# Cross-attention row-max path: move the transposed maxima to the other PSUM pair and reorder the TensorE step around it

A Trainium2 kernel in raw Bass, reviewed for correctness before it was run.

## The reference

~~~python
import numpy as np
import jax
import jax.numpy as jnp
def _softmax(x, axis=-1):
    return jax.nn.softmax(x, axis=axis)
def _gelu(x):
    return jax.nn.gelu(x, approximate=True)
def _silu(x):
    return jax.nn.silu(x)
def _sigmoid(x):
    return jax.nn.sigmoid(x)
def _layernorm(x, axis=-1, eps=1e-05):
    m = jnp.mean(x, axis=axis, keepdims=True)
    v = jnp.var(x, axis=axis, keepdims=True)
    return (x - m) / jnp.sqrt(v + eps)
def _scatter_add(tgt, idx, src, axis=0):
    return tgt.at[idx].add(src)
def _segment_sum(src, seg, n):
    return jax.ops.segment_sum(src, seg, n)
kernel_name = 'mk_decoder_postln_d1_seqx_r4_b3bbca'
def setup_inputs(seed: int=0):
    np.random.seed(seed)
    _w = jnp.asarray
    def _rec_inputs():
        import jax
        import jax.numpy as jnp
        _rk = jax.random.key(seed)
        x = 7.22e-05 + 1 * jax.random.normal(jax.random.fold_in(_rk, 1), (32, 128, 512), jnp.float32)
        _lenS = 128 - jax.random.randint(jax.random.fold_in(_rk, 7), (32,), 0, max(1, 128 // 4) + 1, jnp.int32)
        _lenS2 = 128 - jax.random.randint(jax.random.fold_in(_rk, 8), (32,), 0, max(1, 128 // 4) + 1, jnp.int32)
        _ctx_2048P = jax.random.normal(jax.random.fold_in(_rk, 11), (32, 16, 512), jnp.float32)
        _ctx_2048c = jax.random.dirichlet(jax.random.fold_in(_rk, 511), 0.3 * jnp.ones((16,), jnp.float32), (32, 128))
        _ctx_2048t = jnp.einsum('bsk,bkd->bsd', _ctx_2048c, _ctx_2048P)
        _ctx_2048t = _ctx_2048t * jax.lax.rsqrt(jnp.mean(jnp.square(_ctx_2048t)) + 1e-12) * 0.953939
        ctx_2048 = 4.13588e-05 + 0.999923 * (_ctx_2048t + 0.3 * jax.random.normal(jax.random.fold_in(_rk, 611), (32, 128, 512), jnp.float32))
        return (x, ctx_2048)
    x, ctx_2048 = _rec_inputs()
    def _L0_attn_setup():
        import jax, jax.numpy as jnp
        import numpy as np
        D_MODEL = 512
        N_HEADS = 16
        HEAD_DIM = D_MODEL // N_HEADS
        ROPE_THETA = 10000.0
        BATCH = 2
        SEQ_LEN = 512
        def _apply_rope(x):
            S = x.shape[2]
            inv_freq = 1.0 / ROPE_THETA ** (jnp.arange(0, HEAD_DIM, 2, dtype=jnp.float32) / HEAD_DIM)
            t = jnp.arange(S, dtype=jnp.float32)
            freqs = jnp.outer(t, inv_freq)
            cos = jnp.cos(freqs)
            sin = jnp.sin(freqs)
            x1 = x[..., 0::2]
            x2 = x[..., 1::2]
            rot = jnp.stack([x1 * cos - x2 * sin, x1 * sin + x2 * cos], axis=-1)
            return rot.reshape(x.shape)
        key = jax.random.key(seed)
        ks = jax.random.split(key, 5)
        scale = 1.0 / np.sqrt(D_MODEL)
        x = jax.random.normal(ks[0], (BATCH, SEQ_LEN, D_MODEL), dtype=jnp.float32)
        Wq = jax.random.normal(ks[1], (D_MODEL, D_MODEL), dtype=jnp.float32) * scale
        Wk = jax.random.normal(ks[2], (D_MODEL, D_MODEL), dtype=jnp.float32) * scale
        Wv = jax.random.normal(ks[3], (D_MODEL, D_MODEL), dtype=jnp.float32) * scale
        Wo = jax.random.normal(ks[4], (D_MODEL, D_MODEL), dtype=jnp.float32) * scale
        return {'x': x, 'Wq': Wq, 'Wk': Wk, 'Wv': Wv, 'Wo': Wo}
    _L0_attn_all = _L0_attn_setup()
    _L0_attn_in = {k: v for k, v in _L0_attn_all.items() if k in ('Wq', 'Wk', 'Wv', 'Wo')}
    del _L0_attn_all
    def _L0_xattn_setup():
        import jax, jax.numpy as jnp
        import numpy as np
        N_HEAD = 8
        key = jax.random.key(seed)
        k1, k2, k3 = jax.random.split(key, 3)
        B, D, L = (4, 256, 512)
        q = jax.random.normal(k1, (B, D, L), dtype=jnp.float32)
        k = jax.random.normal(k2, (B, D, L), dtype=jnp.float32)
        v = jax.random.normal(k3, (B, D, L), dtype=jnp.float32)
        gamma = jnp.ones((), dtype=jnp.float32)
        return {'q': q, 'k': k, 'v': v, 'gamma': gamma}
    _L0_xattn_all = _L0_xattn_setup()
    _L0_xattn_in = {k: v for k, v in _L0_xattn_all.items() if k in ('gamma',)}
    del _L0_xattn_all
    def _L0_ffn_setup():
        import jax, jax.numpy as jnp
        import numpy as np
        EPS = 1e-05
        def rms_norm(x):
            return x * jax.lax.rsqrt(jnp.mean(x * x, axis=-1, keepdims=True) + EPS)
        def act_quant(x):
            scale = 127.0 / jnp.clip(jnp.max(jnp.abs(x), axis=-1, keepdims=True), 1e-05)
            q = jnp.clip(jnp.round(x * scale), -128.0, 127.0) / scale
            return x + jax.lax.stop_gradient(q - x)
        def weight_quant(w):
            scale = 1.0 / jnp.clip(jnp.mean(jnp.abs(w)), 1e-05)
            q = jnp.clip(jnp.round(w * scale), -1.0, 1.0) / scale
            return w + jax.lax.stop_gradient(q - w)
        def bitlinear158(x, w, b):
            xq = act_quant(rms_norm(x))
            wq = weight_quant(w)
            return jnp.einsum('bsd,od->bso', xq, wq) + b
        def layer_norm(x, g, b):
            mu = jnp.mean(x, axis=-1, keepdims=True)
            var = jnp.mean((x - mu) ** 2, axis=-1, keepdims=True)
            return (x - mu) * jax.lax.rsqrt(var + EPS) * g + b
        key = jax.random.key(seed)
        ks = jax.random.split(key, 3)
        d, inner = (512, 2048)
        x = jax.random.normal(ks[0], (4, 512, d), dtype=jnp.float32)
        w1 = jax.random.normal(ks[1], (inner, d), dtype=jnp.float32) * 0.02
        b1 = jnp.zeros((inner,), jnp.float32)
        ln_g = jnp.ones((inner,), jnp.float32)
        ln_b = jnp.zeros((inner,), jnp.float32)
        w2 = jax.random.normal(ks[2], (d, inner), dtype=jnp.float32) * 0.02
        b2 = jnp.zeros((d,), jnp.float32)
        return {'x': x, 'w1': w1, 'b1': b1, 'ln_g': ln_g, 'ln_b': ln_b, 'w2': w2, 'b2': b2}
    _L0_ffn_all = _L0_ffn_setup()
    _L0_ffn_in = {k: v for k, v in _L0_ffn_all.items() if k in ('w1', 'b1', 'ln_g', 'ln_b', 'w2', 'b2')}
    del _L0_ffn_all
    return {'x': x, 'ctx_2048': ctx_2048, 'L0_attn_Wq': _L0_attn_in['Wq'], 'L0_attn_Wk': _L0_attn_in['Wk'], 'L0_attn_Wv': _L0_attn_in['Wv'], 'L0_attn_Wo': _L0_attn_in['Wo'], 'L0_xattn_gamma': _L0_xattn_in['gamma'], 'L0_ffn_w1': _L0_ffn_in['w1'], 'L0_ffn_b1': _L0_ffn_in['b1'], 'L0_ffn_ln_g': _L0_ffn_in['ln_g'], 'L0_ffn_ln_b': _L0_ffn_in['ln_b'], 'L0_ffn_w2': _L0_ffn_in['w2'], 'L0_ffn_b2': _L0_ffn_in['b2']}
def reference(x, ctx_2048, L0_attn_Wq, L0_attn_Wk, L0_attn_Wv, L0_attn_Wo, L0_xattn_gamma, L0_ffn_w1, L0_ffn_b1, L0_ffn_ln_g, L0_ffn_ln_b, L0_ffn_w2, L0_ffn_b2):
    import jax
    import jax.numpy as jnp
    def _L0_attn_ref(x, Wq, Wk, Wv, Wo):
        import jax, jax.numpy as jnp
        import numpy as np
        D_MODEL = 512
        N_HEADS = 16
        HEAD_DIM = D_MODEL // N_HEADS
        ROPE_THETA = 10000.0
        BATCH = 2
        SEQ_LEN = 512
        def _apply_rope(x):
            S = x.shape[2]
            inv_freq = 1.0 / ROPE_THETA ** (jnp.arange(0, HEAD_DIM, 2, dtype=jnp.float32) / HEAD_DIM)
            t = jnp.arange(S, dtype=jnp.float32)
            freqs = jnp.outer(t, inv_freq)
            cos = jnp.cos(freqs)
            sin = jnp.sin(freqs)
            x1 = x[..., 0::2]
            x2 = x[..., 1::2]
            rot = jnp.stack([x1 * cos - x2 * sin, x1 * sin + x2 * cos], axis=-1)
            return rot.reshape(x.shape)
        B, S, _ = x.shape
        q = (x @ Wq.T).reshape(B, S, N_HEADS, HEAD_DIM).transpose(0, 2, 1, 3)
        k = (x @ Wk.T).reshape(B, S, N_HEADS, HEAD_DIM).transpose(0, 2, 1, 3)
        v = (x @ Wv.T).reshape(B, S, N_HEADS, HEAD_DIM).transpose(0, 2, 1, 3)
        q = _apply_rope(q)
        k = _apply_rope(k)
        scores = jnp.einsum('bhqd,bhkd->bhqk', q, k) / np.sqrt(HEAD_DIM).astype(np.float32)
        causal = jnp.tril(jnp.ones((S, S), dtype=bool))
        scores = jnp.where(causal, scores, -jnp.inf)
        attn = jax.nn.softmax(scores, axis=-1)
        out = jnp.einsum('bhqk,bhkd->bhqd', attn, v)
        out = out.transpose(0, 2, 1, 3).reshape(B, S, N_HEADS * HEAD_DIM)
        return out @ Wo.T
    def _L0_xattn_ref(q, k, v, gamma):
        import jax, jax.numpy as jnp
        import numpy as np
        N_HEAD = 8
        B, Dq, Lq = q.shape
        Dv, Lk = (v.shape[-2], v.shape[-1])
        h = N_HEAD
        dq = Dq // h
        dv = Dv // h
        qh = q.reshape(B, h, dq, Lq)
        kh = k.reshape(B, h, dq, Lk)
        vh = v.reshape(B, h, dv, Lk)
        scale = 1.0 / jnp.sqrt(jnp.asarray(dq, dtype=q.dtype))
        qk = jnp.einsum('bhdq,bhdl->bhql', qh, kh) * scale
        sm = jax.nn.softmax(qk, axis=-1)
        ret = jnp.einsum('bhql,bhdl->bhdq', sm, vh)
        ret = ret.reshape(B, Dv, Lq)
        return gamma * ret
    def _L0_ffn_ref(x, w1, b1, ln_g, ln_b, w2, b2):
        import jax, jax.numpy as jnp
        import numpy as np
        EPS = 1e-05
        def rms_norm(x):
            return x * jax.lax.rsqrt(jnp.mean(x * x, axis=-1, keepdims=True) + EPS)
        def act_quant(x):
            scale = 127.0 / jnp.clip(jnp.max(jnp.abs(x), axis=-1, keepdims=True), 1e-05)
            q = jnp.clip(jnp.round(x * scale), -128.0, 127.0) / scale
            return x + jax.lax.stop_gradient(q - x)
        def weight_quant(w):
            scale = 1.0 / jnp.clip(jnp.mean(jnp.abs(w)), 1e-05)
            q = jnp.clip(jnp.round(w * scale), -1.0, 1.0) / scale
            return w + jax.lax.stop_gradient(q - w)
        def bitlinear158(x, w, b):
            xq = act_quant(rms_norm(x))
            wq = weight_quant(w)
            return jnp.einsum('bsd,od->bso', xq, wq) + b
        def layer_norm(x, g, b):
            mu = jnp.mean(x, axis=-1, keepdims=True)
            var = jnp.mean((x - mu) ** 2, axis=-1, keepdims=True)
            return (x - mu) * jax.lax.rsqrt(var + EPS) * g + b
        h = jax.nn.silu(bitlinear158(x, w1, b1))
        h = jax.nn.gelu(h, approximate=False)
        h = layer_norm(h, ln_g, ln_b)
        return bitlinear158(h, w2, b2)
    x = _layernorm(x + _L0_attn_ref(x, L0_attn_Wq, L0_attn_Wk, L0_attn_Wv, L0_attn_Wo), axis=-1)
    x = _layernorm(x + _L0_xattn_ref(x, ctx_2048, ctx_2048, L0_xattn_gamma), axis=-1)
    x = _layernorm(x + _L0_ffn_ref(x, L0_ffn_w1, L0_ffn_b1, L0_ffn_ln_g, L0_ffn_ln_b, L0_ffn_w2, L0_ffn_b2), axis=-1)
    return x
_drawn_inputs = setup_inputs
def setup_inputs(seed=0):
    import zlib
    import numpy as np
    out = dict(_drawn_inputs(seed))
    spreads = {'L0_ffn_b1': (0.0, 0.1),
     'L0_ffn_ln_g': (1.0, 0.2),
     'L0_ffn_ln_b': (0.0, 0.1),
     'L0_ffn_b2': (0.0, 0.1)}
    factors = {}
    for name, (base, spread) in spreads.items():
        noise = np.random.default_rng([zlib.crc32(name.encode()), seed]).standard_normal(out[name].shape)
        drawn = base * np.exp(spread * noise) if base else spread * noise
        out[name] = jnp.asarray(drawn.astype(out[name].dtype))
    for name, factor in factors.items():
        out[name] = (out[name] * factor).astype(out[name].dtype)
    return out
~~~

## The kernel before

This version passed the check below.

Parts that the change does not touch are left out, as marked.

~~~python
from contextlib import ExitStack
import concourse.bass as bass
import numpy as np
from concourse import mybir
F32 = mybir.dt.float32
F32R = mybir.dt.float32r
BF16 = mybir.dt.bfloat16
I16 = mybir.dt.int16
ALU = mybir.AluOpType
ACT = mybir.ActivationFunctionType
AX = mybir.AxisListType
P = 128
S = 128
D = 512
KC = D // P
NH = 16
DH = D // NH
HPC = P // DH
XH = 8
XD = S // XH
F = 2048
FC = F // P
EPS = 1e-5
MASKED = -1e30
PARTS = 2
X_BANDS = ((0, 0, 1), (1, 0, 2))
C_BANDS = ((0, 0, 2), (2, 0, 1))
STACK = 3 * XD
ROWS = STACK + PARTS
HALF = P // 2
ROUND = 12582912.0
LOW = 16384.0
def rows(ap, b, n=P):
    return ap[bass.ds(b * n, n), :]
def later(b):
    return not (isinstance(b, int) and b == 0)
def pipeline(eng, NB, depth, step, also=None):
    for t in range(depth + 1):
        step(t, lambda k: k <= t)
        if also:
            also(t)
    for t in range(depth + 1, NB):
        step(t, lambda k: True)
    for t in range(NB, NB + depth):
        step(t, lambda k: t - k < NB)
def self_attention(nc, ctx, tiles, NB, t_in, scratch, w_stage, w_abs, spare, psum, sems):
    def sb(name, shape, dt=F32):
        return tiles.enter_context(nc.sbuf_tensor("a_" + name, shape, dt))
    def sem(name):
        return ctx.enter_context(nc.semaphore("a_" + name))
# ... lines 51 to 73 left out
    kT = sb("kT", [P, KC, P])
    neg_max = sb("neg_max", [P, HPC, KC])
    prob = sb("prob", [P, HPC, KC, P])
    probT = sb("probT", [P, HPC, KC, P])
# ... lines 78 to 139 left out
    CONSTS = 4 + HPC
    def sync(sp, begin):
# ... lines 142 to 184 left out
        def load_ffn(i):
            if i < KC:
                sp.wait_ge(w_lo_done, i + 1)
            else:
                sp.wait_ge(ffn_summed, 2 * (i - KC + 1))
            cols = slice(i % KC * F, (i % KC + 1) * F)
            sp.dma_start(w_stage[:, cols], t_in["w2T" if i < KC else "w1T"][:, cols]).then_inc(ffn_ld, 16)
        for t in range(1, 2 * KC + 2):
            step(t, lambda k: k <= t)
            if t > 1:
                load_ffn(t - 2)
        for t in range(2 * KC + 2, NB):
            step(t, lambda k: True)
        for t in range(NB, NB + 5):
            begin(t - NB)
# ... lines 200 to 268 left out
    def scalar(act):
        for n in range(4):
            act.wait_ge(w_ld[n], 16)
            dst = w_hi[:, :, n * D:(n + 1) * D] if n < 3 else wo_hi[:, :, :]
            act.activation(dst, stage[n][:, :, :], ACT.Copy).then_inc(w_hi_done, 1)
        def query(b):
            act.wait_ge(q_proj, b + 1)
            if later(b):
                act.wait_ge(q_rope, 4 * b)
            act.activation(q_raw[:, :], q_ps[:, :], ACT.Copy,
                           scale=float(1.0 / np.sqrt(np.float32(DH)))).then_inc(q_raw_done, 1)
        def values(b):
            act.wait_ge(v_proj, b + 1)
            if later(b):
                act.wait_ge(av_done, b)
            act.activation(v[:, :, :, :].rearrange("p c j d -> p (c j d)"), v_ps[:, :], ACT.Copy).then_inc(
                v_done, 1)
        def q_transposed(b):
            act.wait_ge(q_tr, b + 1)
            if later(b):
                for j in range(HPC):
                    act.wait_ge(score_done[j], b)
            act.activation(qT[:, :, :], q_ps[:, :].rearrange("p (c n) -> p c n", c=KC), ACT.Copy).then_inc(
                qT_done, 1)
        def k_transposed(b):
            act.wait_ge(k_tr, b + 1)
            act.activation(kT[:, :, :], k_ps[:, :].rearrange("p (c n) -> p c n", c=KC), ACT.Copy).then_inc(
                kT_done, 1)
        def exponentials(b, j):
# ... lines 298 to 300 left out
            for c in range(KC):
                last = act.activation(prob[:, j, c, :], s_ps[j][:, c * P:(c + 1) * P], ACT.Exp,
                                      bias=neg_max[:, j, c:c + 1], accum_out=den[:, j, c:c + 1])
            last.then_inc(exp_done, 1)
        def prob_transposed(b, j):
            act.wait_ge(prob_tr, 4 * b + j + 1)
            if later(b):
                act.wait_ge(av_done, b)
            act.activation(probT[:, j, :, :], s_ps[j][:, :].rearrange("p (c n) -> p c n", c=KC), ACT.Copy).then_inc(
                pT_act, 1)
        def out_high(b):
            act.wait_ge(av_done, b + 1)
            if later(b):
                act.wait_ge(out_done, b)
            act.activation(oT_hi[:, :, :], o_ps[:, :].rearrange("p (c n) -> p c n", c=KC), ACT.Copy).then_inc(
                oT_hi_done, 1)
        def step(t, on):
# ... lines 318 to 335 left out
        def sum_ffn(t):
            if 3 <= t < 2 * KC + 3:
                i = t - 3
                m, c = (1, i) if i < KC else (0, i - KC)
                act.wait_ge(ffn_ld, 16 * (i + 1))
                for half in range(2):
# ... lines 342 to 349 left out
        for t in range(2 * KC + 3, NB):
            step(t, lambda k: True)
        for t in range(NB, NB + 2):
            step(t, lambda k: t - k < NB)
    def vector(dve, begin):
        for n in range(4):
            dve.wait_ge(w_hi_done, n + 1)
            hi, lo = ((w_hi[:, :, n * D:(n + 1) * D], w_lo[:, :, n * D:(n + 1) * D]) if n < 3
                      else (wo_hi[:, :, :], wo_lo[:, :, :]))
            dve.tensor_tensor(lo, stage[n][:, :, :], hi.bitcast(F32), ALU.subtract).then_inc(w_lo_done, 1)
        def rope_k(b):
# ... lines 361 to 378 left out
        def maxima(b, j):
            dve.wait_ge(score_done[j], b + 1)
            if later(b):
                dve.wait_ge(exp_done, 4 * b - 3 + j)
            dve.tensor_reduce(neg_max[:, j, :], s_ps[j][:, :].rearrange("p (c n) -> p c n", c=KC), AX.X, ALU.max,
                              negate=True).then_inc(max_done, 1)
        def normalise(b, j):
            dve.wait_ge(exp_done, 4 * b + j + 1)
# ... lines 387 to 396 left out
        def statistics(b):
# ... lines 398 to 402 left out
            dve.wait_ge(stat_done, 3 * b + 2)
            dve.tensor_scalar(vare[:, :], mv[:, 1:2], EPS, None, ALU.add).then_inc(stat_done, 1)
        def norm_x1(b):
            dve.wait_ge(rstd_done, b + 1)
# ... lines 407 to 454 left out
    def tensor(pe, begin):
# ... lines 456 to 462 left out
        def project(b, n):
            ps, done = ((q_ps, q_proj), (k_ps, k_proj), (v_ps, v_proj))[n]
            if n == 0:
                pe.wait_ge(xT_split, b + 1)
            if not later(b):
                pe.wait_ge(w_lo_done, n + 1)
            else:
                pe.wait_ge((qT_done, kT_done, v_done)[n], b)
            cols = slice(n * D, (n + 1) * D)
# ... lines 472 to 482 left out
        def scores(b):
# ... lines 484 to 488 left out
            for j in range(HPC):
                pe.matmul(s_ps[j][:, :], ident_b[:, :], mask4[:, :, :].rearrange("p j n -> p (j n)"),
                          start=True, stop=False)
            for c in range(KC):
                for j in range(HPC):
# ... lines 494 to 503 left out
        def attend(b):
# ... lines 505 to 509 left out
            for c in range(KC):
                for j in range(HPC):
                    last = pe.matmul(o_ps[DH * j:DH * (j + 1), c * P:(c + 1) * P], v[:, c, j, :],
                                     probT[:, j, c, :], start=True, stop=True)
            last.then_inc(av_done, 1)
        def out_projection(b):
            pe.wait_ge(oT_hi_done, b + 1)
            pe.wait_ge(oT_lo_done, b + 1)
            if not later(b):
                pe.wait_ge(w_lo_done, 4)
            triple(o_ps[:, :], oT_hi, oT_lo, wo_hi, wo_lo).then_inc(out_done, 1)
# ... lines 521 to 549 left out
def cross_attention(nc, ctx, NB, t_in, scratch, psum, sems, weights):
    XG = XH // 2
    PAIRS = XH * KC // 2
    UNITS = XH * KC
    STEPS = XH
# ... lines 555 to 558 left out
    def sb(name, shape, dt=F32):
        return ctx.enter_context(nc.sbuf_tensor("b_" + name, shape, dt))
    def sem(name):
        return ctx.enter_context(nc.semaphore("b_" + name))
# ... lines 563 to 566 left out
    vT = [sb(f"vT{p}", [P, KC, XH, 2 * XD]) for p in range(2)]
    smax = [sb(f"smax{g}", [P, 2, 2, KC]) for g in range(2)]
    neg_max = [sb(f"neg_max{g}", [XG * KC, P]) for g in range(2)]
    max_part = [sb(f"max_part{g}", [XG * KC, PARTS, P], F32R) for g in range(2)]
    den = sb("den", [P, XH * D // P])
    rcp = sb("rcp", [P, XH * D // P])
    gamma = sb("gamma", [P, 1])
    rden = sb("rden", [P, XH * D // P])
    m_all, e_ps, av_ps = psum
    m_ps = [m_all[:, 2 * i:2 * i + 2, :] for i in range(2)]
    const_ld = sem("const_ld")
    ones_done = sem("ones_done")
# ... lines 579 to 585 left out
    mt_done = sem("mt_done")
    neg_done = sems["neg_done"]
    part_done = sem("part_done")
    max_ld = [[sem(f"max_ld{p}{g}") for g in range(2)] for p in range(2)]
# ... lines 590 to 596 left out
    STACK_LOADS = 2 * (len(X_BANDS) + len(C_BANDS))
    MAX_LOADS = 2 * PARTS
    prob, heads = [], []
    def late():
        prob.extend(sb(f"prob{i}", [P, D]) for i in range(8))
        heads.extend(sb(f"heads{g}", [P, D]) for g in range(2))
    def after(s, p):
        return s + p, 1 - p
    def before(s, p):
        return (s + p - 1, 1 - p)
    def pairs(eng, pair, apart=()):
        pair(0, True, False)
        at = 1
        for a in (*apart, NB // 2 - 1):
# ... lines 611 to 615 left out
    def alone(s, at):
        return isinstance(s, int) and s == at
    def sync(sp):
        def load_stacks(s, p, g):
# ... lines 620 to 622 left out
            def part_rows(src, e, part, n):
                rows_of = src[bass.ds(b * (PARTS * P) + part * P, n * P), :].rearrange(
                    "(r h) q -> r h q", h=XH)
                return rows_of[:, XG * g + 2 * e:XG * g + 2 * e + 2, :]
            for e in range(2):
                for band, part, n in X_BANDS:
# ... lines 629 to 656 left out
                sp.wait_ge(ones_done, 4)
                load_stacks(0, 0, 1)
                load_cT(0)
            if k in (1, 2):
                sp.wait_ge(ones_done, 4 + 2 * k)
                load_stacks(0, 1, k - 1)
        def step(s, p, first, last, load):
            t = 2 * s + p
            if not last:
                sp.wait_ge(vT_done, t + 1)
                load_cT(t + 1)
            if not first:
                store_heads(t - 1, 1)
                load_den(t - 1)
            if load:
                for e in range(2):
                    sp.wait_ge(score_done[e], PAIRS * t + PAIRS // 2)
                load_stacks(s + 1, p, 0)
            weights["of"].load(sp, s, p, 0)
            if not first:
                store_rden(t - 1)
            store_heads(t, 0)
            if load:
                for e in range(2):
                    sp.wait_ge(score_done[e], PAIRS * t + PAIRS)
                load_stacks(s + 1, p, 1)
            weights["of"].load(sp, s, p, 1)
        def pair(s, first, last):
            step(s, 0, first, False, not last)
            if not last:
                step(s, 1, False, last, True)
        def main():
            weights["of"].load_first(sp)
            pairs(sp, pair, apart=weights["of"].LOAD_PAIRS)
        def rest(t):
            if t == 0:
                store_heads(NB - 2, 1)
            if t == 1:
                load_den(NB - 2)
            if t == 2:
                store_rden(NB - 2)
                store_heads(NB - 1, 0)
            if t == 3:
                store_heads(NB - 1, 1)
            if t == 4:
                load_den(NB - 1)
            if t == 6:
                store_rden(NB - 1)
        return begin, main, rest
    def ones(pool):
        n = 0
        for c in (cs[0][0], cs[0][1], cs[1][0], cs[1][1]):
            for e in range(2):
                pool.memset(c[HALF * e + 32:HALF * (e + 1), :, :].bitcast(F32), 1.0).then_inc(ones_done, 1)
                n += 1
                pool.wait_ge(ones_done, n)
        for v in vT:
            pool.memset(v[:, :, :, XD:2 * XD], 1.0).then_inc(ones_done, 1)
            n += 1
            pool.wait_ge(ones_done, n)
    def gpsimd(pool):
        def values(s, p, first=False):
            b = 2 * s + p
            pool.wait_ge(cT_ld, 16 * b + 16)
            if not first:
                pool.wait_ge(av_done, STEPS * (b - 1))
            pool.sem_inc(pool_passed, 1)
            pool.tensor_scalar(vT[p][:, :, :, 0:XD], cT_in[:, :, :].rearrange("p c (h d) -> p c h d", h=XH),
                               1.0, 0.0, ALU.mult, ALU.add).then_inc(vT_done, 1)
        def store_max(s, p, g, first=False):
            at = 4 * (2 * s + p) + 2 * g
            pool.wait_ge(neg_done, 2 * (2 * s + p) + g + 1)
            if not first:
                s_before, p_before = before(s, p)
                pool.wait_ge(max_ld[p_before][g], 16 * MAX_LOADS * s_before + 16 * MAX_LOADS)
            pool.sem_inc(pool_passed, 1)
            pool.tensor_scalar(max_part[g][:, 0, :], neg_max[g][:, :], 1.0, 0.0, ALU.mult, ALU.add).then_inc(
                part_done, 1)
            pool.wait_ge(part_done, at + 1)
            pool.tensor_tensor(max_part[g][:, 1, :], neg_max[g][:, :], max_part[g][:, 0, :].bitcast(F32),
                               ALU.subtract).then_inc(part_done, 1)
            pool.wait_ge(part_done, at + 2)
            pool.sem_inc(pool_passed, 1)
            for e in range(2):
                for j in range(PARTS):
                    row = HALF * e + STACK + j
                    pool.dma_start(xs[p][g][row:row + 1, :, :].rearrange("r h q -> r (h q)").bitcast(F32),
                                   max_part[g][2 * KC * e:2 * KC * (e + 1), j, :].bitcast(F32)).then_inc(max_ld[p][g], 16)
        def begin(k):
            if k == 0:
                values(0, 0, first=True)
            if k == 1:
                store_max(0, 0, 0, first=True)
        def step(s, p, first, last):
            store_max(s, p, 1, first=first)
            if not last:
                values(*after(s, p), first=first)
            weights["of"].prepare(pool, 4 * s + 2 * p)
            if not last:
                store_max(*after(s, p), 0)
                weights["of"].prepare(pool, 4 * s + 2 * p + 1)
        def main():
            for n in ("part_st", "cpart_st"):
                pool.wait_ge(sems[n], 16 * PARTS * NB)
            pool.wait_ge(sems["x1_st"], 16 * NB)
            weights["of"].constants(pool)
            for s in range(NB // 2):
                step(s, 0, s == 0, False)
                step(s, 1, False, s == NB // 2 - 1)
        return begin, main
    def scalar(act):
        def copy_heads(b, g, first=False):
            act.wait_ge(av_done, STEPS * b + KC * (g + 1))
            if not first:
                act.wait_ge(heads_st[g], 16 * b)
            act.activation(heads[g][:, :], av_ps[:, :], ACT.Copy).then_inc(heads_done, 1)
        def evict_max(b, g, first=False):
            act.wait_ge(mt_done, 2 * b + g + 1)
            if not first:
                act.wait_ge(part_done, 4 * b + 2 * g - 2)
            act.activation(neg_max[g][:, :], m_ps[0][0:XG * KC, 0, 0:P], ACT.Copy).then_inc(neg_done, 1)
        def step(t, first, second=False, last=False):
            for n in range(STEPS):
                for j in range(XG):
                    k = XG * n + j
                    act.wait_ge(score_done[k % 2], PAIRS * t + k // 2 + 1)
                    if j == 0 and not (first and n < 2):
                        act.wait_ge(av_done, STEPS * t + n - 1)
                    act.activation(prob[k % 8][:, :], e_ps[bank_of(UNITS * t + k)][:, :], ACT.Exp, scale=0.25).then_inc(
                        exp_done, 1)
                    if j == 0 and n == 1 and not first:
                        copy_heads(t - 1, 1, first=second)
                    if j == 0 and n == 5:
                        copy_heads(t, 0, first=first)
                if n == 0:
                    evict_max(t, 1, first=first)
                if n == 4 and not last:
                    evict_max(t + 1, 0)
        def pair(s, first, last):
            step(2 * s, first)
            step(2 * s + 1, False, second=first, last=last)
        evict_max(0, 0, first=True)
        pairs(act, pair)
        copy_heads(NB - 1, 1)
    def vector(dve):
        def pair_max(b, u):
            slot, qc = divmod(u, KC)
            g, j = divmod(slot, 2)
            dve.wait_ge(max_score, PAIRS * b + u + 1)
            dve.tensor_reduce(smax[g][:, :, j, qc], m_ps[u % 2][:, :, :], AX.X, ALU.max,
                              negate=True).then_inc(max_done, 1)
        def reciprocals(b, first=False):
            dve.wait_ge(den_ld, 32 * b + 32)
            dve.reciprocal(rcp[:, :], den[:, :]).then_inc(rden_done, 1)
            dve.wait_ge(rden_done, 2 * b + 2)
            if not first:
                dve.wait_ge(rden_st, 16 * b)
            dve.tensor_scalar(rden[:, :], rcp[:, :], gamma[:, 0:1], None, ALU.mult).then_inc(rden_done, 1)
        def begin(u, to):
            while u < to:
                pair_max(0, u)
                u += 1
        def step(s, p, first, second, last):
            t = 2 * s + p
            for n in range(STEPS):
                if n == 5 and not first:
                    reciprocals(t - 1, first=second)
                if not last:
                    for j in range(2):
                        pair_max(t + 1, 2 * n + j)
        def pair(s, first, last):
            step(s, 0, first, False, False)
            weights["of"].scale(dve, s)
            if not last:
                step(s, 1, False, first, False)
        def main():
            dve.memset(rcp[:, :], 0.0).then_inc(rden_done, 1)
            dve.wait_ge(rden_done, 1)
            dve.wait_ge(const_ld, 32)
            pairs(dve, pair, apart=(weights["of"].SCALE_PAIR,))
        def rest(t):
            if t == 2:
                reciprocals(NB - 2)
            if t == 6:
                reciprocals(NB - 1)
        return begin, main, rest
    def tensor(pe):
        def max_unit(s, p, u, first=False, after_mt=None):
            b = 2 * s + p
            slot, qc = divmod(u, KC)
            g, j = divmod(slot, 2)
            if u % (PAIRS // 2) == 0:
                pe.wait_ge(stack_ld[p][g], 16 * STACK_LOADS * s + 16 * STACK_LOADS)
            if not (first and u < 2):
                pe.wait_ge(max_done, PAIRS * b + u - 1)
            if after_mt is not None:
                pe.wait_ge(neg_done, after_mt)
            for e in range(2):
                last = pe.matmul(m_ps[u % 2][:, e, :], xs[p][g][half(e, STACK), j, qc * P:(qc + 1) * P],
                                 cs[p][g][half(e, STACK), j, :], start=True, stop=True)
            last.then_inc(max_score, 1)
        def transpose_max(s, p, g, beside):
            pe.wait_ge(max_done, beside)
            pe.transpose(m_ps[0][0:XG * KC, 0, 0:P], smax[g][:, :, :, :].rearrange("p e b c -> p (e b c)"),
                         ident[:, :]).then_inc(mt_done, 1)
        def products(s, p, n, part, first=False):
            b = 2 * s + p
            g, lc = divmod(n, KC)
            if part == (1 if lc == 0 else 0):
                pe.wait_ge(exp_done, UNITS * b + XG * n + XG)
                if n == 0:
                    pe.wait_ge(vT_done, b + 1)
                if lc == 0 and not (first and g == 0):
                    pe.wait_ge(heads_done, 2 * b + g)
            if lc == 0:
                if part == 0:
                    return
                cols = slice(0, D)
            else:
                cols = slice(part * D // 2, (part + 1) * D // 2)
            for h in range(XG):
                e, j = divmod(h, 2)
                last = pe.matmul(av_ps[2 * XD * h:2 * XD * (h + 1), cols], vT[p][:, lc, XG * g + h, :],
                                 prob[(XG * n + 2 * j + e) % 8][:, cols], start=(lc == 0),
                                 stop=(lc == KC - 1 and part == 1))
            if part == 1:
                last.then_inc(av_done, 1)
        def score(s, p, u, halves, first):
            t = 2 * s + p
            n, j = divmod(u, 2)
            g, lc = divmod(n, KC)
            if u % (PAIRS // 2) == 0:
                pe.wait_ge(max_ld[p][g], 16 * MAX_LOADS * s + 16 * MAX_LOADS)
            free = UNITS * t + 2 * u + halves[-1] - 2
            if free > 0:
                pe.wait_ge(exp_done, free)
            for e in halves:
                pe.matmul(e_ps[bank_of(UNITS * t + 2 * u + e)][:, :], cs[p][g][half(e), j, lc * P:(lc + 1) * P],
                          xs[p][g][half(e), j, :], start=True, stop=True).then_inc(score_done[e], 1)
        def step(s, p, first, second, last):
            t = 2 * s + p
            def attended(n, part):
                if n:
                    products(s, p, n - 1, part, first=first)
                elif not first:
                    products(*before(s, p), STEPS - 1, part)
            for n in range(STEPS):
                score(s, p, 2 * n, (0, 1), first)
                for j in range(2):
                    if not last:
                        u = 2 * n + j
                        max_unit(*after(s, p), u, after_mt={2: 2 * t + 2, 10: 2 * t + 3}.get(u))
                    if j == 0:
                        attended(n, 0)
                    score(s, p, 2 * n + 1, (j,), first)
                attended(n, 1)
                if n == 0:
                    transpose_max(s, p, 1, PAIRS * (t + 1) + (0 if last else 1))
                if n == 4 and not last:
                    transpose_max(*after(s, p), 0, PAIRS * (t + 1) + 9)
        def pair(s, first, last):
            step(s, 0, first, False, False)
            step(s, 1, False, first, last)
        def begin(u, to):
            if u == 0:
                pe.wait_ge(ones_done, 10)
                pe.wait_ge(const_ld, 32)
            while u < to:
                max_unit(0, 0, u, first=True, after_mt=1 if u == 10 else None)
                if u == 9:
                    transpose_max(0, 0, 0, 9)
                u += 1
        def main():
            pe.wait_ge(sems["sum_done"], NB)
            pairs(pe, pair)
            for part in range(2):
                products(NB // 2 - 1, 1, STEPS - 1, part)
        return begin, main
    return late, ones, (sync, gpsimd, scalar, vector, tensor), xs[1][1]
def feed_forward(nc, ctx, NB, t_in, scratch, stage, w_abs, psum, sems, out):
    N1 = F // D
    B1_ROWS = 3
    RING = 6
    def sb(name, shape, dt=F32):
        return ctx.enter_context(nc.sbuf_tensor("c_" + name, shape, dt))
    def sem(name):
        return ctx.enter_context(nc.semaphore("c_" + name))
    w1 = sb("w1", [P, KC, F], BF16)
    w2 = sb("w2", [P, FC, D], BF16)
    w_total = sb("w_total", [P, 2, P])
    w_mean = sb("w_mean", [P, 2])
    w_scale = sb("w_scale", [P, 2])
    ident = sb("ident", [P, P])
    ident_b = sb("ident_b", [P, P], BF16)
    b1_rows = sb("b1_rows", [B1_ROWS, F], F32R)
    ln_g = sb("ln_g", [P, F])
    ln_b = sb("ln_b", [P, F])
    b2 = sb("b2", [P, D])
    neg_half = sb("neg_half", [P, 1])
    magic_low = sb("magic_low", [P, 1])
    neg_low = sb("neg_low", [P, 1])
    head = sb("head", [P, D])
    rden = sb("rden", [P, D])
    x1 = sb("x1", [P, D])
    x2_head = sb("x2_head", [P, D])
    x2_sum = sb("x2_sum", [P, D])
    x2 = sb("x2", [P, D])
    up_bn = sb("up_bn", [P, 6])
    up_mv = sb("up_mv", [P, 2])
    up_var = sb("up_var", [P, 1])
    up_rstd = sb("up_rstd", [P, 1])
    up_max = sb("up_max", [P, 1])
    up_ratio = sb("up_ratio", [P, 1])
    up_ms = sb("up_ms", [P, 1])
    up_rms = sb("up_rms", [P, 1])
    up_top = sb("up_top", [P, 1])
    up_inv = sb("up_inv", [P, 1])
    up_q = sb("up_q", [P, 1])
    up_dq = sb("up_dq", [P, RING])
    up_undq = sb("up_undq", [P, 1])
    up_undq_part = sb("up_undq_part", [P, B1_ROWS], F32R)
    undqT = sb("undqT", [B1_ROWS, P], F32R)
    x2_rnd = sb("x2_rnd", [P, D])
    xqT = sb("xqT", [P, KC, P], BF16)
    h_even, square, ln_even, h_rnd = [stage[:, i * F:(i + 1) * F] for i in range(KC)]
    h_act = (h_even, sb("h_odd", [P, F])[:, :])
    h_ln = (ln_even, sb("ln_odd", [P, F])[:, :])
    mid_sum = sb("mid_sum", [P, 2])
    mid_neg = sb("mid_neg", [P, 2])
    mid_ss = sb("mid_ss", [P, 2])
    mid_var = sb("mid_var", [P, 1])
    mid_rstd = sb("mid_rstd", [P, 1])
    dn_ss = sb("dn_ss", [P, 1])
    dn_max = sb("dn_max", [P, 1])
    dn_ms = sb("dn_ms", [P, 1])
    dn_rms = sb("dn_rms", [P, 1])
    dn_top = sb("dn_top", [P, 1])
    dn_inv = sb("dn_inv", [P, 1])
    dn_q = sb("dn_q", [P, 1])
    dn_dq = sb("dn_dq", [P, 1])
    hqT = sb("hqT", [P, FC, P], BF16)
    x2_again = sb("x2_again", [P, D])
    x2_b2 = sb("x2_b2", [P, D])
    y_sum = sb("y_sum", [P, D])
    dn_bn = sb("dn_bn", [P, 6])
    dn_mv = sb("dn_mv", [P, 2])
    dn_var = sb("dn_var", [P, 1])
    dn_rstd = sb("dn_rstd", [P, 1])
    result = sb("result", [P, D])
    w_acc, w_tmp = [w2[:, FC // 2 * i:FC // 2 * (i + 1), :].rearrange("p a b -> p (a b)").bitcast(F32) for i in range(2)]
    b1_in = w_acc[0:1, :]
    b1_lo = w_tmp[0:1, :].bitcast(F32R)
    h_ps, (xqT_ps, *hqT_banks), y_ps = psum
    hqT_ps = [bank[:, :].bitcast(BF16) for bank in hqT_banks]
    xqT_half = xqT_ps[:, 0:D // 2].bitcast(BF16)
    h_low = h_rnd[:, :].bitcast(BF16)
    x2_low = x2_rnd[:, :].bitcast(BF16)
    undqT_ps = xqT_ps[0:B1_ROWS, D // 2:D // 2 + P]
    const_ld = sem("const_ld")
    vector_ld = sem("vector_ld")
    b1_ld = sem("b1_ld")
    b1_split = sem("b1_split")
    b1_rows_ld = sem("b1_rows_ld")
    pool_const = sem("pool_const")
    w_ld = sem("w_ld")
    w_summed = sem("w_summed")
    w_sum_st = sem("w_sum_st")
    w_total_ld = sem("w_total_ld")
    w_mean_done = sem("w_mean_done")
    w_scale_done = sem("w_scale_done")
    w_scaled = sem("w_scaled")
    w_clipped = sem("w_clipped")
    w_done = sem("w_done")
    up_ld = sem("up_ld")
    heads_scaled = sem("heads_scaled")
    x2_sum_done = sem("x2_sum_done")
    up_stat = sem("up_stat")
    up_var_done = sem("up_var_done")
    up_rstd_done = sem("up_rstd_done")
    up_ratio_done = sem("up_ratio_done")
    up_ms_done = sem("up_ms_done")
    x2_done = sem("x2_done")
    x2_st = sem("x2_st")
    up_max_done = sem("up_max_done")
    up_rms_done = sem("up_rms_done")
    up_top_done = sem("up_top_done")
    up_inv_done = sem("up_inv_done")
    up_q_done = sem("up_q_done")
    up_dq_done = sem("up_dq_done")
    undq_done = sem("undq_done")
    xq_done = sem("xq_done")
# ... lines 1048 to 1082 left out
    CONSTS = 2
    VECTORS = 3
    class Weights:
        LOAD_PAIRS = (7, 9)
        SCALE_PAIR = 3
        SLOTS = (14, 34)
        def load_first(self, sp):
            sp.dma_start(b1_in, t_in["b1"].unsqueeze(0)).then_inc(b1_ld, 16)
        def load(self, sp, s, p, half):
            if not isinstance(s, int):
                return
            c = 2 * p + half
            cols = slice(c * F, (c + 1) * F)
            if s == 0 and c == 2:
                sp.wait_ge(b1_split, 2)
                sp.dma_start(b1_rows[1:2, :].bitcast(F32), b1_lo.bitcast(F32)).then_inc(b1_rows_ld, 16)
                sp.dma_start(b1_rows[2:3, :].bitcast(F32), b1_rows[0:1, :].bitcast(F32)).then_inc(b1_rows_ld, 16)
            if s == 7:
                sp.wait_ge(w_done, c + 1)
                sp.dma_start(stage[:, cols], t_in["w2T"][:, cols]).then_inc(w_ld, 16)
            if s == 9 and c == 0:
                sp.dma_start(ln_g[:, :], t_in["ln_g"].partition_broadcast(P)).then_inc(vector_ld, 16)
            if s == 9 and c == 1:
                sp.dma_start(ln_b[:, :], t_in["ln_b"].partition_broadcast(P)).then_inc(vector_ld, 16)
            if s == 9 and c == 2:
                sp.dma_start(b2[:, :], t_in["b2"].partition_broadcast(P)).then_inc(vector_ld, 16)
                sp.dma_start(ident_b[:, :], t_in["ident_b"]).then_inc(const_ld, 16)
# ... lines 1110 to 1148 left out
        def round(self, pool, m, c, work):
            part = stage[:, c * F:(c + 1) * F]
            dst = (w1 if m == 0 else w2)[:, :, :].rearrange("p a b -> p (a b)")
            n = KC * m + c
            if work == 0:
                pool.wait_ge(w_scale_done, 1)
                if m == 0:
                    pool.wait_ge(b1_rows_ld, 32)
                else:
                    pool.wait_ge(w_ld, 16 * (c + 1))
                pool.tensor_scalar(part, part, w_scale[:, m:m + 1], ROUND, ALU.mult, ALU.add).then_inc(w_scaled, 1)
# ... lines 1160 to 1165 left out
        def scale(self, dve, s):
            if isinstance(s, int) and s == self.SCALE_PAIR:
                dve.wait_ge(w_mean_done, 1)
                dve.reciprocal(w_scale[:, :], w_mean[:, :]).then_inc(w_scale_done, 1)
# ... lines 1170 to 1417 left out
    def scalar(act):
# ... lines 1419 to 1428 left out
        def xq_transposed(b):
# ... lines 1430 to 1432 left out
            act.activation(xqT[:, :, :], xqT_half.bitcast(I16).rearrange("p (c n) -> p c n", c=KC),
                           ACT.Identity, bias=neg_low[:, 0:1]).then_inc(xqT_done, 1)
            act.activation(undqT[:, :], undqT_ps, ACT.Copy).then_inc(xqT_done, 1)
        def hq_transposed(b):
            act.wait_ge(hqT_tr, 2 * b + 1)
# ... lines 1438 to 1494 left out
    def vector(dve, rest):
# ... lines 1496 to 1528 left out
        def x2_max(b):
            if later(b):
                dve.wait_ge(up_top_done, b)
            dve.wait_ge(x2_done, b + 1)
            dve.tensor_reduce(up_max[:, :], x2[:, :], AX.X, ALU.max, apply_absolute_value=True).then_inc(
                up_max_done, 1)
        def offset(b):
# ... lines 1536 to 1546 left out
        def h_max(b):
            if later(b):
                dve.wait_ge(dn_top_done, b)
            dve.wait_ge(h_ln_done, b + 1)
            dve.tensor_reduce(dn_max[:, :], h_ln[b % 2], AX.X, ALU.max, apply_absolute_value=True).then_inc(
                dn_max_done, 1)
        def down(b):
# ... lines 1554 to 1660 left out
    def tensor(pe):
        pe.wait_ge(const_ld, 16 * CONSTS)
        pe.wait_ge(sems["exp_done"], XH * KC * NB)
        pe.wait_ge(sems["max_done"], XH * KC // 2 * NB)
        pe.wait_ge(sems["neg_done"], 2 * NB)
        pe.wait_ge(sems["heads_done"], 2 * NB)
        def transpose_h(b, g):
# ... lines 1668 to 1683 left out
        def multiply_up(b):
            pe.wait_ge(xqT_done, 2 * b + 2)
            if not later(b):
                pe.wait_ge(w_done, KC)
                pe.wait_ge(b1_rows_ld, 32)
            else:
                pe.wait_ge(silu_done, b)
            for n in range(N1):
                pe.matmul(h_ps[:, n, :], undqT[:, :], b1_rows[:, n * D:(n + 1) * D], start=True, stop=False)
            for n in range(N1):
                for c in range(KC):
# ... lines 1695 to 1697 left out
        def multiply_down(b):
            pe.wait_ge(hqT_act, b + 1)
            pe.wait_ge(hqT_dve, b + 1)
            if later(b):
                pe.wait_ge(y_sum_done, b)
            else:
                pe.wait_ge(w_done, 2 * KC)
            for c in range(FC):
# ... lines 1706 to 1727 left out
def decoder_layer(nc, NB, t_in, out):
    def dram(name, shape, dt=F32):
        return nc.dram_tensor(name, shape, dt, kind="Internal").ap()
# ... lines 1731 to 1738 left out
    with ExitStack() as ctx:
        stage = ctx.enter_context(nc.sbuf_tensor("stage", [P, KC * F], F32))
        w_abs = ctx.enter_context(nc.sbuf_tensor("w_abs", [P, 2, 2 * KC], F32))
        psum = (ctx.enter_context(nc.psum_tensor("wide", [P, F // D, D], F32)),
                [ctx.enter_context(nc.psum_tensor(f"bank{i}", [P, D], F32)) for i in range(3)],
                ctx.enter_context(nc.psum_tensor("sums", [P, D], F32)))
        sems = {n: ctx.enter_context(nc.semaphore(n))
                for n in ("x1_st", "part_st", "cpart_st", "sum_done", "exp_done", "max_done", "neg_done", "heads_done",
                          "rden_done", "rden_st")}
        sems["heads_st"] = [ctx.enter_context(nc.semaphore(f"heads_st{g}")) for g in range(2)]
# ... lines 1749 to 1803 left out
def kernel(**inputs):
# ... lines 1805 to 1808 left out
    NB = x.shape[0]
# ... lines 1810 to 1824 left out
    t_in = {k[3:]: nc.dram_tensor(k, v.shape, mybir.dt.from_np(v.dtype), kind="ExternalInput").ap()
# ... lines 1826 to 1828 left out
    out = nc.dram_tensor("out_0", (NB * P, D), F32, kind="ExternalOutput").ap()
# ... lines 1830 to 1833 left out
~~~

## The change

The row maxima of each head group are transposed into PSUM, copied out by ScalarE and handed to GpSimd. The change puts that transpose in `m_ps[1]` instead of `m_ps[0]`, so it can be issued one max unit earlier, right after an even unit has gone to `m_ps[0]`. The TensorE step is unrolled so that the transposes sit between the attention products and the odd scores. The waits that protect the bank move from units 2 and 10 to units 1 and 9, so the maxima should reach GpSimd sooner.

~~~diff
--- before.py
+++ after.py
@@ -773,9 +773,9 @@
         def evict_max(b, g, first=False):
             act.wait_ge(mt_done, 2 * b + g + 1)
             if not first:
                 act.wait_ge(part_done, 4 * b + 2 * g - 2)
-            act.activation(neg_max[g][:, :], m_ps[0][0:XG * KC, 0, 0:P], ACT.Copy).then_inc(neg_done, 1)
+            act.activation(neg_max[g][:, :], m_ps[1][0:XG * KC, 0, 0:P], ACT.Copy).then_inc(neg_done, 1)
         def step(t, first, second=False, last=False):
             for n in range(STEPS):
                 for j in range(XG):
                     k = XG * n + j
@@ -856,9 +856,9 @@
                                  cs[p][g][half(e, STACK), j, :], start=True, stop=True)
             last.then_inc(max_score, 1)
         def transpose_max(s, p, g, beside):
             pe.wait_ge(max_done, beside)
-            pe.transpose(m_ps[0][0:XG * KC, 0, 0:P], smax[g][:, :, :, :].rearrange("p e b c -> p (e b c)"),
+            pe.transpose(m_ps[1][0:XG * KC, 0, 0:P], smax[g][:, :, :, :].rearrange("p e b c -> p (e b c)"),
                          ident[:, :]).then_inc(mt_done, 1)
         def products(s, p, n, part, first=False):
             b = 2 * s + p
             g, lc = divmod(n, KC)
@@ -901,31 +901,31 @@
                 elif not first:
                     products(*before(s, p), STEPS - 1, part)
             for n in range(STEPS):
                 score(s, p, 2 * n, (0, 1), first)
-                for j in range(2):
-                    if not last:
-                        u = 2 * n + j
-                        max_unit(*after(s, p), u, after_mt={2: 2 * t + 2, 10: 2 * t + 3}.get(u))
-                    if j == 0:
-                        attended(n, 0)
-                    score(s, p, 2 * n + 1, (j,), first)
+                if not last:
+                    max_unit(*after(s, p), 2 * n)
+                attended(n, 0)
+                if n == 0:
+                    transpose_max(s, p, 1, PAIRS * (t + 1))
+                if n == 4 and not last:
+                    transpose_max(*after(s, p), 0, PAIRS * (t + 1) + 8)
+                score(s, p, 2 * n + 1, (0,), first)
+                if not last:
+                    max_unit(*after(s, p), 2 * n + 1, after_mt={1: 2 * t + 2, 9: 2 * t + 3}.get(2 * n + 1))
+                score(s, p, 2 * n + 1, (1,), first)
                 attended(n, 1)
-                if n == 0:
-                    transpose_max(s, p, 1, PAIRS * (t + 1) + (0 if last else 1))
-                if n == 4 and not last:
-                    transpose_max(*after(s, p), 0, PAIRS * (t + 1) + 9)
         def pair(s, first, last):
             step(s, 0, first, False, False)
             step(s, 1, False, first, last)
         def begin(u, to):
             if u == 0:
                 pe.wait_ge(ones_done, 10)
                 pe.wait_ge(const_ld, 32)
             while u < to:
-                max_unit(0, 0, u, first=True, after_mt=1 if u == 10 else None)
-                if u == 9:
-                    transpose_max(0, 0, 0, 9)
+                max_unit(0, 0, u, first=True, after_mt=1 if u == 9 else None)
+                if u == 8:
+                    transpose_max(0, 0, 0, 8)
                 u += 1
         def main():
             pe.wait_ge(sems["sum_done"], NB)
             pairs(pe, pair)
~~~

## The check

The check is the build for the chip, then a run in the instruction-level simulator with its race detector on. The run must end, and the outputs must be finite and agree with the reference within bounds. The ways it can end:

A. it passes
B. a data race: two accesses to the same memory (SBUF, PSUM or DRAM) that nothing orders, a PSUM bank conflict among them
C. a semaphore race: a wait that different increments can meet, or an increment or clear that is not ordered with a wait and can change what the wait sees
D. deadlock or hang: instructions wait on each other for ever, whether the build finds the cycle, the simulator stops, or the run times out
E. NaN or inf turns up in an output or on the way
F. wrong values: finite, but they differ from the reference by more than the check allows
G. a read of memory that was never written or still holds another tile's data, or an access out of bounds
H. the build refuses the kernel: no space, an operand or instruction that the hardware rules do not allow, or a check of the builder such as low-precision accumulation
I. the chip stops the program with an error

## The review, before the run

Constants: `PAIRS` = 16, `UNITS` = 32, `STEPS` = 8, `XG` = 4, `NB` = 32.

**Bank reuse, `m_ps[1]`.** Unit u writes `m_ps[u % 2]`.
- The group-1 transpose waits `max_done >= PAIRS * (t + 1)`, so unit 15 of batch t, the last user of `m_ps[1]`, has been reduced.
- The group-0 transpose waits for `+ 8`, so unit 7 has been reduced.
- In both cases `smax[g]` is complete, and the unit just issued (0 or 8) is in `m_ps[0]`, a different bank.
- The next writers of `m_ps[1]` are units 1 and 9, and both carry a `neg_done` wait. This is safe.

**`neg_done` values.** `evict_max(0, 0)` gives 1, `evict_max(t, 1)` gives 2t+2 and `evict_max(t + 1, 0)` gives 2t+3. The table `{1: 2 * t + 2, 9: 2 * t + 3}` matches these.

**`begin`.** Unit 8 is issued, the transpose waits `max_done >= 8`, and unit 9 waits `neg_done >= 1`. `evict_max(0, 0, first=True)` is ScalarE's first cross-attention instruction and depends on no score. The call sites are not shown. The old code already waited on the same value one unit later, so this looks safe.

**`smax` and `neg_max` reuse.** `smax[g]` is rewritten only after a later unit's `max_score`, which follows the transpose in TensorE order. `neg_max[g]` is still guarded by `part_done >= 4b + 2g - 2`. Both are unchanged.

**Order between TensorE and ScalarE (least trusted).** The wait moved ahead of a score that the eviction depends on. ScalarE's `step` runs the four exponentials of n = 0 (k = 0..3), and only after that inner loop does it reach `if n == 0: evict_max(t, 1, first=first)`. The exponential for k = 3 waits `score_done[k % 2], PAIRS * t + k // 2 + 1`, which is `score_done[1] >= 16t + 2`.

TensorE at n = 0, t = 0 now issues:
1. `score(0, (0, 1))`: `score_done[0]` = 1 and `score_done[1]` = 1.
2. `max_unit(u=0)`, then `attended(0, 0)`, which does nothing in the first step.
3. `transpose_max(s, p, 1, 16)`: `mt_done` = 2.
4. `score(1, (0,))`: `score_done[0]` = 2.
5. `max_unit(u=1, after_mt=2)`: waits `neg_done >= 2`.
6. `score(1, (1,))`, which would raise `score_done[1]` to 2.

At item 5 `neg_done` is 1, from the prologue eviction alone. ScalarE has finished k = 0, 1 and 2. It now waits for `score_done[1] >= 2`, which only item 6 supplies. The eviction that would raise `neg_done` to 2 lies behind that exponential. TensorE's queue is in order, so item 6 cannot pass item 5. Each engine waits for the other.

No other increment breaks the cycle. In the code shown, `neg_done` rises only in `evict_max` and `score_done` only in `score`. GpSimd's `store_max(0, 0, 1)` also needs `neg_done >= 2`. VectorE stops at `pair_max(1, 1)` for `max_score`. The first step is called with `last=False`, so unit 1 is not skipped.

The old order escaped this. Both halves of score 1 were issued before the transpose, and the wait sat on unit 2, after `score(2, (0, 1))`, so ScalarE could always reach its eviction.

The same cycle exists at n = 4. Unit 9 waits for 2t+3, whose eviction follows k = 19, and k = 19 needs `score(9, (1,))`, which is issued after unit 9.

**Shapes, dtypes, numerics.** The transpose output is still `[16, 128]` fp32 inside one bank, and ScalarE reads the same slice. The arithmetic is unchanged.

A 1%, B 2%, C 1%, D 94%, E 0.5%, F 0.5%, G 0.5%, H 0.3%, I 0.2%.

Forecast: D.

## The result

The version deadlocked.

~~~text
DeadlockException: Deadlock detected!
simulate(): machine quiescent with 45 timeline(s) still parked — deadlock:
  core 0 I-13452: parked on SemWait { wait: SyncWait { sync_type: semaphore, id: 122, ant_name: Some("b_max_score"), wait_mode: sem_ge_imm, wait_value: Some(18), wait_reg: None }, receive_overhead_ns: 7 }
  core 0 I-13454: parked on DeviceAcquire { device: Engine { engine: DVE, component: WAIT_STAGE }, role: OTHER, parts: DeviceParts { mask: 65535, mode: 0 } }
  core 0 I-13456: parked on DeviceAcquire { device: Engine { engine: DVE, component: WAIT_STAGE }, role: OTHER, parts: DeviceParts { mask: 65535, mode: 0 } }
  core 0 I-13458: parked on DeviceAcquire { device: Engine { engine: DVE, component: WAIT_STAGE }, role: OTHER, parts: DeviceParts { mask: 65535, mode: 0 } }
  core 0 I-13460: parked on DeviceAcquire { device: Engine { engine: DVE, component: WAIT_STAGE }, role: OTHER, parts: DeviceParts { mask: 65535, mode: 0 } }
  core 0 I-13462: parked on DeviceAcquire { device: Engine { engine: DVE, component: WAIT_STAGE }, role: OTHER, parts: DeviceParts { mask: 65535, mode: 0 } }
  core 0 I-13464: parked on DeviceAcquire { device: Engine { engine: DVE, component: WAIT_STAGE }, role: OTHER, parts: DeviceParts { mask: 65535, mode: 0 } }
  core 0 I-13466: parked on DeviceAcquire { device: Engine { engine: DVE, component: WAIT_STAGE }, role: OTHER, parts: DeviceParts { mask: 65535, mode: 0 } }
  core 0 I-13468: parked on DeviceAcquire { device: Engine { engine: DVE, component: WAIT_STAGE }, role: OTHER, parts: DeviceParts { mask: 65535, mode: 0 } }
  core 0 I-13476: parked on DeviceAcquire { device: Engine { engine: DVE, component: ISSUE_QUEUE }, role: OTHER, parts: DeviceParts { mask: 65535, mode: 0 } }
  core 0 I-20571: parked on DeviceAcquire { device: Engine { engine: PE, component: WAIT_STAGE }, role: OTHER, parts: DeviceParts { mask: 65535, mode: 0 } }
  core 0 I-20571: parked on SemWait { wait: SyncWait { sync_type: semaphore, id: 106, ant_name: Some("neg_done"), wait_mode: sem_ge_imm, wait_value: Some(2), wait_reg: None }, receive_overhead_ns: 29 }
  core 0 I-20572: parked on DeviceAcquire { device: Engine { engine: PE, component: WAIT_STAGE }, role: OTHER, parts: DeviceParts { mask: 65535, mode: 0 } }
  core 0 I-20574: parked on DeviceAcquire { device: Engine { engine: PE, component: WAIT_STAGE }, role: OTHER, parts: DeviceParts { mask: 65535, mode: 0 } }
  core 0 I-20576: parked on DeviceAcquire { device: Engine { engine: PE, component: WAIT_STAGE }, role: OTHER, p
~~~

## The repair

A later version passed the same check. Against the failing version:

~~~diff
--- before.py
+++ after.py
@@ -778,26 +778,26 @@
         def step(t, first, second=False, last=False):
             for n in range(STEPS):
                 for j in range(XG):
                     k = XG * n + j
                     act.wait_ge(score_done[k % 2], PAIRS * t + k // 2 + 1)
                     if j == 0 and not (first and n < 2):
                         act.wait_ge(av_done, STEPS * t + n - 1)
                     act.activation(prob[k % 8][:, :], e_ps[bank_of(UNITS * t + k)][:, :], ACT.Exp, scale=0.25).then_inc(
                         exp_done, 1)
+                    if j == 1 and n == 0:
+                        evict_max(t, 1, first=first)
+                    if j == 1 and n == 4 and not last:
+                        evict_max(t + 1, 0)
                     if j == 0 and n == 1 and not first:
                         copy_heads(t - 1, 1, first=second)
                     if j == 0 and n == 5:
                         copy_heads(t, 0, first=first)
-                if n == 0:
-                    evict_max(t, 1, first=first)
-                if n == 4 and not last:
-                    evict_max(t + 1, 0)
         def pair(s, first, last):
             step(2 * s, first)
             step(2 * s + 1, False, second=first, last=last)
         evict_max(0, 0, first=True)
         pairs(act, pair)
         copy_heads(NB - 1, 1)
     def vector(dve):
         def pair_max(b, u):
             slot, qc = divmod(u, KC)
~~~

## Which parts matter

Each of these was run through the same check:

- only the part of the repair at lines 787 to 787 (from `if j == 0 and n == 1 and not first:`) of the failing version: failed with a data race ("PsumBankConflict: PSUM bank conflict (core 0): Activation READ(wide) and the earlier DVE READ(wide) both use PSUM bank 2, partitions 0-31, and nothing orders them: the earlier instruction is DVE instruction #791 and engine Activation is only synchronized with DVE instructions through #788. Two engines may not access one 2048-byte PSUM bank within the same 32-partition quadrant at the same time, reads included and whether or not their bytes overlap (here partitions 0-127 on DVE and 0-15 on Activation): the bank is one single-ported RAM per partition and t")
- only the part of the repair at lines 791 to 794 (from `if n == 0:`) of the failing version: deadlocked, as before

## Why

**The fault.** TensorE now waits for a ScalarE eviction before it issues a score that ScalarE needs in order to reach that eviction. The three lines are:
- in TensorE's `step`, `max_unit(*after(s, p), 2 * n + 1, after_mt={1: 2 * t + 2, 9: 2 * t + 3}.get(2 * n + 1))`;
- directly after it, `score(s, p, 2 * n + 1, (1,), first)`;
- in ScalarE's `step`, `if n == 0:` with `evict_max(t, 1, first=first)`, placed after the whole inner loop over `j`.

**Code order at t = 0, n = 0.**
- TensorE: `score(0, (0, 1))`, unit 0, the group-1 transpose (`mt_done` = 2), `score(1, (0,))`, unit 1 with its wait `neg_done >= 2`, then `score(1, (1,))`.
- ScalarE: the prologue `evict_max(0, 0, first=True)` (`neg_done` = 1), exponentials k = 0, 1, 2 and 3, then `evict_max(0, 1)`, which would make `neg_done` 2.

**The cycle.** Exponential k = 3 waits for `score_done[1] >= 0 + 3 // 2 + 1 = 2`. Only `score(0, (0, 1))` has raised `score_done[1]`, so it stands at 1. The second increment is in `score(1, (1,))`, behind unit 1 in TensorE's order. Unit 1 waits for the eviction, which is behind k = 3 in ScalarE's order.

**The message.** The PE entry is parked on `neg_done` with value 2. The waits in the table are 2t+2 and 2t+3, and the prologue's is 1, so 2 can only be unit 1 at t = 0. The DVE entry is parked on `b_max_score` with value 18. `PAIRS * b + u + 1` = 16 + 1 + 1 gives b = 1, u = 1, the reduction of the product TensorE is holding back. The printed text is cut before any ScalarE entry, so that side rests on the code.

**Why the old order ran.** Both halves of score 1 were issued before the transpose, and the `neg_done` wait sat on unit 2. ScalarE could always pass k = 3 and reach its eviction.

**The repair.** It moves both evictions inside the inner loop, after j = 1.
- At n = 0 the eviction then follows k = 1, which needs only `score_done[1] >= 16t + 1`, supplied by `score(0, (0, 1))`.
- At n = 4 it follows k = 17, which needs 16t + 9, supplied by `score(8, (0, 1))`.

TensorE issues both scores, and the transposes, before the waits on units 1 and 9. This removes the cycle; it does not merely silence the check. The bank choice and the new TensorE order are left as they were and pass.

**The partial runs.**
- Adding the early calls alone leaves the late ones in place, so each eviction in ScalarE's `step` runs twice. That run no longer reported the deadlock but stopped on `PsumBankConflict`, an Activation read against a DVE read of bank 2.
- A second eviction finds its `mt_done` wait already met and is not ordered against the reductions of later odd units. It also raises `neg_done` an extra time, which can release a later unit early. The counts in the message fit the first of the two: #788 is `pair_max(0, 15)` and #791 is `pair_max(1, 1)`.
- Removing the late calls alone still deadlocks. `neg_done` then never passes 1.

Both hunks are therefore needed: the call must be moved, not added or dropped.

**Not settled.** The n = 4 pair has the same cycle by the code: unit 9 against k = 19, which needs `score(9, (1,))`. The n = 0 deadlock comes first, so no run shows it alone; repairing only n = 0 was not run. An eviction after j = 2 also looks free of the cycle by the same count (not run).

## On a chip

Yes, it would hang. The cycle is in the program's own waits, and the Trainium skill's page "TensorE: Matmul & The Clock Gate" says matmuls stay in program order while ScalarE's queue is strict FIFO, so neither engine can step past its wait. The skill's "Debugging Trainium Hangs" lists unsatisfiable semaphore waits as a cause of kernel hangs; no chip run is shown.

## The review in hindsight

The review was right, in both letter and cause. The deciding step was writing out TensorE's issue order for n = 0 and placing ScalarE's eviction in its own order: "The exponential for k = 3 waits `score_done[k % 2], PAIRS * t + k // 2 + 1`, which is `score_done[1] >= 16t + 2`", which "only item 6 supplies".

Its numbers match the tool's text. It had TensorE held at `neg_done >= 2` and VectorE held at `pair_max(1, 1)`, and the log shows waits for 2 and for 18.

It did not stop at the local check that the new `neg_done` values fit the table and protect the bank. Those checks were correct, and the repaired version keeps the same bank and waits. The fault lay in where the wait stood relative to the next score. It also found the second instance at n = 4, which the repair treats in the same way. No real flaw shows.

## What to carry to other kernels

When a cross-engine wait moves earlier in one engine's program, check that everything the signalling engine needs from the waiting engine before its increment, directly or through another engine, has already been issued ahead of the wait. A correct semaphore value is not enough: write both engines' orders side by side for one trip, with real counts. When the signalling call is moved in turn, remove the old call as well; the run with both calls ended in a PSUM bank conflict, and the run with neither deadlocked.
